# A change to a kernel

A Trainium2 kernel in raw Bass. Each change is traced through the code before it is run; then its result is given, and at the end why.

## The inputs

From the reference program:

~~~python
kernel_name = 'mk_metaformer_d2_conv_nchw384_r4_8709e0'
~~~

The reference program's inputs, by name, type and shape:

~~~text
x: float32 [4, 96, 56, 56]
L0_conv_w_v: float32 [96, 1, 3, 3]
L0_conv_b_v: float32 [96]
L0_conv_w_q: float32 [96, 1, 3, 3]
L0_conv_b_q: float32 [96]
L0_conv_w_k: float32 [96, 1, 3, 3]
L0_conv_b_k: float32 [96]
L0_conv_w_off1: float32 [96, 1, 3, 3]
L0_conv_b_off1: float32 [96]
L0_conv_ln_g: float32 [96]
L0_conv_ln_b: float32 [96]
L0_conv_w_off2: float32 [2, 96]
L0_conv_w_out: float32 [96, 96]
L0_ffn_gate_w: float32 [96, 4]
L0_ffn_gate_b: float32 [4]
L0_ffn_w1: float32 [4, 96, 384]
L0_ffn_b1: float32 [4, 384]
L0_ffn_w2: float32 [4, 384, 96]
L0_ffn_b2: float32 [4, 96]
L1_conv_w77: float32 [96, 1, 7, 7]
L1_conv_b77: float32 [96]
L1_conv_w53: float32 [96, 1, 5, 3]
L1_conv_b53: float32 [96]
L1_conv_w35: float32 [96, 1, 3, 5]
L1_conv_b35: float32 [96]
L1_conv_w7w: float32 [96, 1, 1, 7]
L1_conv_w7h: float32 [96, 1, 7, 1]
L1_conv_w5w: float32 [96, 1, 1, 5]
L1_conv_w5h: float32 [96, 1, 5, 1]
L1_ffn_gate_w: float32 [96, 4]
L1_ffn_gate_b: float32 [4]
L1_ffn_w1: float32 [4, 96, 384]
L1_ffn_b1: float32 [4, 384]
L1_ffn_w2: float32 [4, 384, 96]
L1_ffn_b2: float32 [4, 96]
~~~

## The kernel

This version passes the check below. Parts that the changes do not touch are left out, as marked.

~~~python
import math
from collections import namedtuple
from contextlib import ExitStack
import concourse.bass as bass
from concourse import mybir
F32 = mybir.dt.float32
F32R = mybir.dt.float32r
I32 = mybir.dt.int32
U32 = mybir.dt.uint32
ALU = mybir.AluOpType
ACT = mybir.ActivationFunctionType
AX_X = mybir.AxisListType.X
NB, C, SIDE = 4, 96, 56
PIX = SIDE * SIDE
KSIDE = SIDE // 2
POINTS = KSIDE * KSIDE
E, HID = 4, 384
SCALE = 32 ** -0.5
SUB = 2 * SIDE
NSUB = 4
TILE = NSUB * SUB
TILES = PIX // TILE
SUBS = TILES * NSUB
CHUNKS = E * HID // 128
CPE = HID // 128
G = 3
Q = 4
QPIX = PIX // Q
QROWS = SIDE // Q
QPTS = POINTS // Q
HPTS = QPTS // 2
GQ = 2 * Q
VBLK = QPIX // SUB
YCOL = QPIX // 2
PAD_A, PAD_C = 1, 3
ROWS_A = QROWS + 2 * PAD_A
CG = 6
CGROUPS = C // CG
# ... lines 39 to 41 left out
K_IN, K_OUT = CG * BAND, CG * QROWS
XCOLS = BANDS * SIDE
T_OWN, T_PIX, T_ATT = 4, 5, 7
FILLS = CGROUPS // 2
FILL_STEP, FILL_CHUNK, FILL_PITCH, FILL_MM = 4, 2, 7, 3
LN_C_EPS, LN_T_EPS, TOPK_EPS = 1e-6, 1e-5, 1e-9
LN_EPS = {"c": LN_C_EPS, "f": LN_T_EPS}
# ... lines 49 to 55 stand in the diff
NORM_SLOT = {0: ("a", 2), 1: ("c", 0), 2: ("a", 3), 3: ("c", 1), 4: ("c", 2), 5: ("c", 3)}
ATTN_SLOT = {2: 0, 3: 2}
CONV_SLOT = [1, 3, 4, 5]
LEAD = 15
START_JOBS = {0: [("a0", 0), ("a0", 1)], 1: [("a0", 2), ("a0", 3)], 2: [("a0", 4), ("a0", 5)],
# ... lines 61 to 68 stand in the diff
for _slot, _p in STEPS:
    if _slot < 0:
        _todo = [(what[0], int(what[1]), tile) for what, tile in START_JOBS.get(_p, [])]
    elif _p <= 2:
# ... lines 73 to 85 left out
for _i, _step in enumerate(STEPS):
    LATE[_step] = [job for job in JOBS[STEPS[_i - 1]] if job.place == 1] if _i > 0 else []
# ... lines 88 to 104 stand in the diff
        if 0 <= i < FILLS * FILL_PITCH:
            return b, i // FILL_PITCH, i % FILL_PITCH
    return None, None, None
def metaformer_kernel(nc, a, out):
    with ExitStack() as ctx:
# ... lines 110 to 113 left out
        def sem(name):
            return ctx.enter_context(nc.semaphore(name))
        def scratch(name, shape):
            return nc.dram_tensor(name, shape, F32, kind="Internal").ap()
        norm = {"a": scratch("norm_a", (NB, C, (SIDE + 2 * PAD_A) * SIDE)),
                "c": scratch("norm_c", (NB, SIDE + 2 * PAD_C, C, SIDE))}
        pad = {"a": PAD_A, "c": PAD_C}
        x_in = a["x"].rearrange("b c h w -> b c (h w)")
        x_attn = scratch("x_attn", (NB + 1, C, PIX))[1:NB + 1]
# ... lines 123 to 129 stand in the diff
        ln_src = {"a": x_in, "c": x_ffn0}
        ffn_src = [(x_attn, x_conv)[l][b] for l, b in FFN]
# ... lines 132 to 135 left out
        zeros = sb("zeros", [128, PAD_C * SIDE])
# ... lines 137 to 195 left out
        xq = x_mem[:, 0:G * ROWS_A * SIDE].rearrange("p (g n) -> p g n", g=G)
        xt = x_mem[0:K_IN, :].rearrange("p (r g x) -> p r g x", g=CGROUPS, r=BANDS)
        vq_mem = sb("vq_mem", [128, 2 * G * QPIX])
        value = vq_mem[:, 0:G * QPIX].rearrange("p (g n) -> p g n", g=G)
        query = vq_mem[:, G * QPIX:2 * G * QPIX].rearrange("p (g n) -> p g n", g=G)
        kon_mem = sb("kon_mem", [128, 2 * G * QPTS + 4 * 2 * G * 128])
        key = kon_mem[:, 0:G * QPTS].rearrange("p (g n) -> p g n", g=G)
        off = kon_mem[:, G * QPTS:2 * G * QPTS].rearrange("p (g n) -> p g n", g=G)
# ... lines 204 to 208 left out
        pixels = pix_mem[0:SUB, :]
        v_tok = pixels[:, 0:VBLK * Q * C].rearrange("p (q j c) -> p q j c", j=VBLK, q=Q)
# ... lines 211 to 225 left out
        m2 = sb("m2", [128, G, Q * C])
        rows_w = m2[0:32, :, :].rearrange("p g n -> p (g n)")[:, 0:CONV_W]
        res_mem = sb("res_mem", [128, CGROUPS * XCOLS])
        x_res = res_mem[0:C, 0:PIX]
# ... lines 230 to 237 left out
        h_ps = [bank(f"h_ps{i}") for i in range(H_BANKS)]
        y_ps = [bank(f"y_ps{i}") for i in range(Y_BANKS)]
        lt_ps, lb_ps, lg_ps, at_ps = bank("lt_ps"), bank("lb_ps"), bank("lg_ps"), bank("at_ps")
# ... lines 241 to 244 left out
        taps_spread = sem("taps_spread")
# ... lines 246 to 252 stand in the diff
        wc_done = sem("wc_done")
# ... lines 254 to 270 left out
        norm_st = {(k, b, i): sem(f"norm_st_{k}{b}{i}") for k in "ac" for b in range(NB) for i in range(2)}
# ... lines 272 to 285 left out
        xq_ld = sem("xq_ld")
        a_step = sem("a_step")
        at_full = sem("at_full")
        at_free = sem("at_free")
# ... lines 290 to 295 left out
        values_st = sem("values_st")
# ... lines 297 to 299 left out
        attn_st = [sem(f"attn_st{q}") for q in range(Q)]
        acc_ld = [sem(f"acc_ld{i}") for i in range(PARTS)]
        xt_ld = sem("xt_ld")
        conv_st = [sem(f"conv_st{b}") for b in range(NB)]
# ... lines 304 to 310 stand in the diff
        at_order = [("attn", 0), ("attn", 1), ("attn", 2), ("gen", 0), ("conv", 0), ("attn", 3), ("gen", 1),
                    ("conv", 1), ("conv", 2), ("conv", 3)]
# ... lines 313 to 327 stand in the diff
                at = FILL_STEP * CHUNKS + FILL_CHUNK + FILL_PITCH * (FILLS // PARTS * (piece + 1) - 1) + 5
                ahead, p = divmod(at // CHUNKS, TILES)
                CONV_STORE[CONV_SLOT[b] + ahead, p] = b, piece
                ACC_LOAD[CONV_SLOT[b], 3 + piece] = b, piece
        def norm_stores(norm, parity, tiles=TILES):
            return 16 * sum(job.norm == norm and job.n % 2 == parity and job.tile < tiles for job in PLACED)
        def f_count(job):
            return TILES * job.image + job.tile
        def ring(tau):
# ... lines 337 to 342 stand in the diff
            sp.dma_start(ident[:, :], a["c_ident"]).then_inc(ident_ld, 16)
            sp.wait_ge(pool_set, 2)
            def zero_pads(k):
                n = pad[k] * SIDE
                for edge in range(2):
                    if k == "a":
                        dst = norm[k][:, :, edge * (n + PIX):edge * (n + PIX) + n].rearrange("b c n -> c b n")
                    else:
                        rows = slice(edge * (PAD_C + SIDE), edge * (PAD_C + SIDE) + PAD_C)
                        dst = norm[k][:, rows].rearrange("b y c x -> b (y c x)").rearrange("b (c n) -> c b n", c=C)
                    sp.dma_start(dst, zeros[0:C, 0:n].unsqueeze(1).broadcast_to([C, NB, n])).then_inc(pads_done[k], 16)
            def const(dst, src):
                sp.dma_start(dst, src).then_inc(const_ld, 16)
# ... lines 356 to 368 left out
            def load_norm(n):
# ... lines 370 to 377 left out
                else:
                    u = job.image
                    src = ffn_src[u]
# ... lines 381 to 386 left out
                sp.dma_start(ln_x[n % 2][:, :], src[:, tile_cols(job.tile)]).then_inc(ln_loaded[n % 2], 16)
            def store_norm(job):
                if job.kind == "c":
                    k, b = job.norm
                    at = job.tile * TILE + pad[k] * SIDE
                    sp.wait_ge(ln_moved, job.n + 1)
                    if k == "a":
                        dst, src = norm[k][b][:, at:at + TILE], ln_cm[job.n % 2][:, :]
                    else:
# ... lines 396 to 402 stand in the diff
                    sp.wait_ge(a_step, A_ALL * b)
# ... lines 404 to 413 stand in the diff
                    if b == 0:
                        sp.wait_ge(pads_done["c"], 16 * 2)
                    else:
                        sp.wait_ge(at_free, AT["conv", b - 1] + FILLS)
                for i in range(2):
                    sp.wait_ge(norm_st["c", b, i], norm_stores(("c", b), i, BAND_TILES[r]))
# ... lines 420 to 439 left out
            def load_acc(b, part):
                if part == 0:
                    sp.wait_ge(ffn_st[SLOT[0, b]], 16 * TILES)
                    if b % 2 == 0:
                        sp.wait_ge(at_free, AT["attn", b + b // 2] + AT_USES)
                    else:
                        for q in range(Q):
                            sp.wait_ge(attn_st[q], 16 * NB)
# ... lines 448 to 452 left out
            def store_conv(b, part):
                sp.wait_ge(at_free, AT["conv", b] + FILLS // PARTS * (part + 1))
# ... lines 455 to 457 left out
            def load_taps():
                sp.wait_ge(wc_done, 1)
                with nc.allow_non_contiguous_dma("small"):
                    sp.dma_start(wc_dram.rearrange("(g c) n -> c g n", g=G), w_c[0::Q]).then_inc(wc_st, 16)
                    sp.dma_start(bc_dram.rearrange("(g c) -> c g", g=G), b_c[0::Q, 0]).then_inc(wc_st, 16)
# ... lines 463 to 469 left out
                            .then_inc(toep_ld, 16)
# ... lines 471 to 484 stand in the diff
                sp.dma_start(x_attn[b][:, cols], x_res[:, cols]).then_inc(attn_st[q], 16)
            load_norm(0)
            load_norm(1)
# ... lines 488 to 543 stand in the diff
                if u is not None:
# ... lines 545 to 556 left out
        def _(act):
            act.sem_inc(gelu_done, H_BANKS)
            def load(dst, src):
                act.dma_start(dst, src).then_inc(taps_ld, 16)
# ... lines 561 to 601 left out
            def take_off(b, h):
                full(b, AT_OFF + h)
                act.copy(off_t[:, h, :], at_ps[0:HPTS, 0:G * 128]).then_inc(at_free, 1)
            def take_value(b, j):
                full(b, AT_VAL + j)
                act.copy(v_tok[:, :, j, :].rearrange("p q c -> p c q"),
                         at_ps[0:SUB, 0:G * 128].rearrange("p (c q) -> p c q", q=Q)).then_inc(at_free, 1)
            def take_key(b, h):
                full(b, AT_KEY + h)
                act.copy(key_t[:, h, :], at_ps[0:HPTS, 0:G * 128]).then_inc(at_free, 1)
            def take_kv(b):
# ... lines 613 to 618 left out
                ins.then_inc(at_free, 1)
            def take_m2(b, g):
                full(b, AT_M2 + g)
                act.copy(m2[:, g, :], at_ps[:, 0:Q * C]).then_inc(at_free, 1)
# ... lines 623 to 625 left out
            def tanh_pos(b):
                act.wait_ge(o_step, O_STEPS * b + 10)
                act.activation(o_pos[:, :, :], o_pos[:, :, :], ACT.Tanh).then_inc(o_tanh, 1)
# ... lines 629 to 631 left out
            def take_gates(u):
# ... lines 633 to 635 left out
                act.copy(g_tr[:, :], lg_ps[0:SE, 128:128 + SUB]).then_inc(g_moved, 1)
# ... lines 637 to 660 stand in the diff
                        act.wait_ge(h_full, CHUNKS * k + c + 1)
                        act.wait_ge(hid_used, CHUNKS * k + c + 1)
                        act.activation(hidden[c % HID_RING][:, :], h_ps[c % H_BANKS][:, 0:TILE], ACT.Gelu,
# ... lines 664 to 669 left out
                    for job in JOBS[slot, p]:
                        if slot < 0 and c == LEAD_APPLY[job.place] or slot >= 0 and c == APPLY and job.place == 0:
# ... lines 672 to 678 stand in the diff
                    if p == 0 and c == 3 and u is not None:
                        take_gates(u)
                if (slot, p) == (-1, 2):
                    act.wait_ge(taps_spread, 1)
                    act.copy(all_w[:, :], at_ps[:, 0:CONV_W]).then_inc(taps_set, 1)
        N_CONST, N_TAPS = const_count[0], taps_count[0]
        @block.gpsimd
        def _(pool):
            pool.memset(zeros[:, :], 0.0).then_inc(pool_set, 1)
# ... lines 688 to 692 left out
            def scale_rows(job):
# ... lines 694 to 697 left out
                pool.tensor_tensor(ln_rstd[n % 2][:, :], ln_ve[n % 2][:, :], minus_half[0:SUB, 0:NSUB], ALU.pow)\
                    .then_inc(ln_scale, 1)
            def scale_off(b):
                pool.wait_ge(o_var, b + 1)
# ... lines 702 to 736 stand in the diff
                    pe.matmul(at_ps[:, 0:C], w_out_q[:, g * 128:(g + 1) * 128], ident[0:C, 0:C],
                              start=True, stop=True).then_inc(wexp_ps, 1)
                pe.wait_ge(wexp_done, G)
            def turn_in(job):
# ... lines 741 to 744 left out
                for s in range(NSUB):
                    last = pe.transpose(lt_ps[0:SUB, s * C:(s + 1) * C], ln_x[n % 2][:, s * SUB:(s + 1) * SUB],
                                        ident[0:C, 0:C])
                last.then_inc(ln_turned, 1)
            def turn_back(job):
# ... lines 750 to 755 left out
                last.then_inc(ln_back, 1)
            def scores(job):
# ... lines 758 to 765 left out
                last.then_inc(scored, 1)
            def second(k, l, c):
                e, j = c // CPE, c % CPE
                pe.wait_ge(gelu_done, H_BANKS + CHUNKS * k + c + 1)
# ... lines 770 to 773 left out
            def first(k, l, c):
                pe.wait_ge(gelu_done, CHUNKS * k + c + 1)
# ... lines 776 to 780 left out
            def use(b, i):
                if AT["attn", b] + i > 0:
                    pe.wait_ge(at_free, AT["attn", b] + i)
            def turn(b, i, src, width):
                use(b, i)
                for g in range(G):
                    last = pe.transpose(at_ps[0:width, g * 128:(g + 1) * 128], src(g), ident[:, :])
                last.then_inc(at_full, 1)
            def turn_off(b, h):
                if h == 0:
# ... lines 791 to 796 stand in the diff
                    pe.wait_ge(a_step, A_ALL * b + A_TAPS)
                turn(b, AT_KEY + h, lambda g: key[:, g, h * HPTS:(h + 1) * HPTS], HPTS)
            def keys_values(b):
                pe.wait_ge(val_done, b + 1)
                use(b, AT_KV)
                for g in range(G):
                    for h in range(2):
                        last = pe.matmul(at_ps[:, g * 128:(g + 1) * 128], val_t[:, h, g * 128:(g + 1) * 128],
                                         key_t[:, h, g * 128:(g + 1) * 128], start=(h == 0), stop=(h == 1))
                last.then_inc(at_full, 1)
            def times_w_out(b, g):
                use(b, AT_M2 + g)
                pe.matmul(at_ps[:, 0:Q * C], kv[:, g, :], w_exp[:, g, :], start=True, stop=True)\
                    .then_inc(at_full, 1)
            def times_query(b, i):
# ... lines 812 to 829 stand in the diff
                        keys_values(b)
                    elif M2_CHUNK <= c < M2_CHUNK + G:
# ... lines 832 to 837 stand in the diff
                             ident[0:SUB, 0:SUB]).then_inc(g_turned, 1)
            def make_toeplitz(n, i):
                pe.wait_ge(at_free, AT["gen", n] + i)
# ... lines 841 to 844 left out
                for j, ro in enumerate(rows):
                    last = pe.matmul(at_ps[0:K_IN, j * CGROUPS * 7:(j + 1) * CGROUPS * 7],
                                     pick[:, CG * (QROWS - 1 - ro):CG * (QROWS - 1 - ro) + K_IN], taps_cd[:, :],
                                     start=True, stop=True)
                last.then_inc(at_full, 1)
            def conv_fill(b, f, i):
                if i == 0:
                    pe.wait_ge(at_free, AT["conv", b] + f)
                    if f == 0:
                        pe.wait_ge(xt_ld, 16 * BANDS * (b + 1))
                for n in range(FILL_MM * i, min(14, FILL_MM * (i + 1))):
# ... lines 856 to 858 left out
                    last = pe.matmul(ps[:, :, x0:x1], toep(g, dx), xt[:, :, g, x0 + dx - 3:x1 + dx - 3],
                                     start=(n % 7 == 0), stop=(n % 7 == 6))
                    if n == 13:
# ... lines 862 to 871 stand in the diff
                        first(TILES * u + p, FFN[u][0], c)
# ... lines 873 to 877 left out
                    for job in JOBS[slot, p]:
                        if c == TURN_IN[job.place]:
                            turn_in(job)
                        if c == (BACK if slot >= 0 else LEAD_BACK) and job.place == 0:
# ... lines 882 to 888 stand in the diff
                    if (slot, p) in GEN_STEP and c in (3, 5, 7, 9):
# ... lines 890 to 902 left out
        def _(dve):
# ... lines 904 to 984 left out
            def sum_residual(u, m):
# ... lines 986 to 992 left out
                dve.tensor_tensor(ffn_out[:, :], part[:, 0, :], res[:, :], ALU.add).then_inc(summed, 1)
            def taps3(out_ap, in_ap, n, g, base, at, step, stride):
                side = SIDE // stride
                rows_in = in_ap.rearrange("p (r x) -> p r x", x=SIDE)
                rows_out = out_ap.rearrange("p (r x) -> p r x", x=side)
                order = [(0, 1)] + [(dy, dx) for dy in range(3) for dx in range(3) if (dy, dx) != (0, 1)]
                done = []
                for i, (dy, dx) in enumerate(order):
                    x0 = 1 if dx == 0 else 0
                    x1 = side - 1 if dx == 2 and stride == 1 else side
                    c0 = stride * x0 + dx - 1
                    nr = QROWS // stride
                    src = rows_in[:, dy:dy + stride * (nr - 1) + 1:stride, c0:c0 + stride * (x1 - x0 - 1) + 1:stride]
                    dst = rows_out[:, :, x0:x1]
                    w = w_a[:, n, g, dy * 3 + dx:dy * 3 + dx + 1]
                    def op(i=i, src=src, dst=dst, w=w):
                        if i == 0:
                            ins = dve.tensor_scalar(dst, src, w, b_a[:, n, g:g + 1], ALU.mult, ALU.add)
                        else:
                            dve.wait_ge(a_step, base + at + step * (i - 1) + 1)
                            ins = dve.scalar_tensor_tensor(dst, src, w, dst, ALU.mult, ALU.add)
                        ins.then_inc(a_step, 1)
                    done.append(op)
                return done
# ... lines 1017 to 1033 stand in the diff
                for g0, groups, part_t in toep_parts[n:]:
                    src = at_ps[0:K_IN, 0:rows * CGROUPS * 7].rearrange("p (r t) -> p t r", r=rows)[
# ... lines 1036 to 1040 left out
                ins.then_inc(at_free, 1)
            def add_fill(b, f):
                dve.wait_ge(at_full, AT["conv", b] + f + 1)
# ... lines 1044 to 1048 left out
                ins.then_inc(at_free, 1)
# ... lines 1050 to 1057 left out
            def add_y(b, i):
                if i == 0:
# ... lines 1060 to 1066 stand in the diff
                link = chain(b, 0)
                v = off_t[:, :, :].rearrange("p h (c q) -> p h q c", q=Q)
# ... lines 1069 to 1075 left out
                dve.tensor_scalar(o_ve[:, :], o_mv[:, :, 1], LN_T_EPS, None, ALU.add).then_inc(o_var, 1)
            def apply_off(b):
# ... lines 1078 to 1102 left out
            def positions(b):
# ... lines 1104 to 1110 left out
                link(dve.tensor_scalar(o_fl[:, :, :], o_fl[:, :, :], 0.0, float(SIDE - 2), ALU.max, ALU.min))
                dve.tensor_tensor(o_w[:, :, :], o_pos[:, :, :], o_fl[:, :, :], ALU.subtract)
# ... lines 1113 to 1119 stand in the diff
                    ins = dve.tensor_tensor(o_cw[:, k, :], wy[:, 0, :], wx[:, 1, :], ALU.mult)
                link(ins)
            def sample_row(b, r):
                full = [HPTS, GQ, C]
                total = off_t[:, :, :].rearrange("p h n -> p (h n)").rearrange("p (g c) -> p g c", c=C)
                n = [VAL_STEPS * b + 3 * r]
                def corner(k):
                    return corner_pairs[:, r, :, k * C:(k + 1) * C]
                def weight(k):
                    return o_cw[:, 2 * r + k, :].unsqueeze(2).broadcast_to(full)
                def link(ins):
                    ins.then_inc(val_step, 1)
                    n[0] += 1
                    dve.wait_ge(val_step, n[0])
                dve.wait_ge(gathered[r], 16 * GQ * (b + 1))
                for k in range(2):
                    to = total if 2 * r + k == 0 else o_n[:, :, :]
                    link(dve.tensor_tensor(to, corner(k), weight(k), ALU.mult))
                    if 2 * r + k == 3:
                        vt = val_t[:, :, :].rearrange("p h (c q) -> p h q c", q=Q)
                        dve.tensor_tensor(vt, total.rearrange("p (h q) c -> p h q c", h=2),
                                          o_n[:, :, :].rearrange("p (h q) c -> p h q c", h=2), ALU.add)\
                            .then_inc(val_done, 1)
                    elif 2 * r + k > 0:
                        link(dve.tensor_tensor(total, total, o_n[:, :, :], ALU.add))
# ... lines 1145 to 1186 left out
            ORDER = ("normalize0", "combine0", "split_late", "combine1", "normalize1", "combine2", "split0", "scores",
                     "combine3", "gates", "sum", "sum_experts", "sum_residual", "end")
            READY = dict(normalize0=2.4, combine0=3.95, split_late=4.2, combine1=6.95, normalize1=7.8, combine2=9.95,
                         split0=10.0, scores=10.6, combine3=12.95, gates=13, sum=13, sum_experts=13, sum_residual=13,
# ... lines 1191 to 1200 stand in the diff
                        done = ((first - slot) * TILES + FILL_STEP - p) * CHUNKS + FILL_CHUNK + FILL_PITCH * f + 4.9
                        names = [m for m in ORDER if READY[m] >= done]
                        if 0 <= done < CHUNKS and names[0] == name:
# ... lines 1204 to 1217 stand in the diff
                    here |= {"combine0", "combine1", "combine2", "combine3", "sum", "sum_experts", "sum_residual"}
                if 0 in jobs:
# ... lines 1220 to 1245 stand in the diff
                    if name == "normalize0" and 0 in jobs:
                        normalize(jobs[0])
                    if name == "normalize1" and 1 in jobs:
# ... lines 1249 to 1286 left out
    for name, value in {**inputs, **_constants()}.items():
# ... lines 1288 to 1294 left out
~~~

## The check

Each version is built for the chip and then run in the instruction-level simulator with its race detector on. The run must end, and the outputs must be finite and agree with the reference within bounds. A version can fail by a data race, a semaphore race, a deadlock, NaN or inf, wrong values, a read of memory that it has not written, or a refusal by the build. The simulator fills memory that was never written with NaN and refuses most reads of bytes that still belong to an earlier tile.

## Change 1, to the kernel above

~~~diff
--- before.py
+++ after.py
@@ -49,7 +49,6 @@
 PARTS = 4
 HID_RING, H_BANKS, Y_BANKS = 4, 2, 2
 XRING = 8
-QUARTER_TILES = 4
 FFN = [(0, 0), (0, 1), (0, 2), (1, 0), (0, 3), (1, 1), (1, 2), (1, 3)]
 SLOTS = len(FFN)
 SLOT = {image: u for u, image in enumerate(FFN)}
@@ -61,8 +60,8 @@
               3: [("a0", 6), ("a1", 0)], 4: [("a1", 1), ("a1", 2)], 5: [("a1", 3), ("a1", 4)],
               6: [("a1", 5), ("a1", 6)], 11: [("f0", 0), ("f0", 1)], 12: [("f0", 2), ("f0", 3)],
               13: [("f0", 4), ("f0", 5)], 14: [("f0", 6), ("a2", 0)]}
-START_ATTN = {4: (0, 0), 5: (0, 1), 6: (0, 2), 7: (0, 3), 8: (0, 4), 9: (0, 5), 10: (0, 6),
-              11: (1, 0), 12: (1, 1), 13: (1, 2), 14: (1, 3)}
+START_ATTN = {4: [(0, 0)], 5: [(0, 1)], 6: [(0, 2)], 7: [(0, 3)], 8: [(0, 4)], 9: [(1, 0), (0, 5)], 10: [(1, 1), (0, 6)],
+              11: [(1, 2)], 12: [(1, 3)]}
 STEPS = [(-1, p) for p in range(LEAD)] + [(slot, p) for slot in range(SLOTS) for p in range(TILES)]
 Job = namedtuple("Job", "n place kind image tile norm step")
 JOBS, PLACED = {}, []
@@ -88,17 +87,17 @@
 GATE_STEP = {(-1, LEAD - 1): 0, **{(slot, TILES - 1): slot + 1 for slot in range(SLOTS - 1)}}
 def ffn_slot(slot):
     return slot if slot >= 0 else None
-def attn_stage(slot, p):
+def attn_stages(slot, p):
     if slot < 0:
-        return START_ATTN.get(p, (None, None))
+        return START_ATTN.get(p, [])
     if slot == 0 and p < 3:
-        return 1, p + 4
+        return [(1, p + 4)]
     for b, first in ATTN_SLOT.items():
         if slot == first and p >= 3:
-            return b, p - 3
+            return [(b, p - 3)]
         if slot == first + 1 and p < 3:
-            return b, p + 4
-    return None, None
+            return [(b, p + 4)]
+    return []
 def conv_chunk(slot, p, c):
     for b, first in enumerate(CONV_SLOT):
         i = ((slot - first) * TILES + p - FILL_STEP) * CHUNKS + c - FILL_CHUNK
@@ -123,7 +122,7 @@
         x_ffn0 = scratch("x_ffn0", (NB + 1, C, PIX))[1:NB + 1]
         x_conv = scratch("x_conv", (NB + 1, C, PIX))[1:NB + 1]
         x_out = out.rearrange("b c h w -> b c (h w)")
-        value_pairs = [scratch(f"value_pairs{b}", (PIX, 2, C)) for b in range(NB)]
+        value_pairs = [scratch(f"value_pairs{b}", (PIX + 1, 2, C)) for b in range(NB)]
         wc_dram = scratch("wc_dram", (C, 49))
         bc_dram = scratch("bc_dram", (C,))
         gates_dram = scratch("gates_dram", (SLOTS + 1, E * PIX))[1:SLOTS + 1]
@@ -246,7 +245,7 @@
         taps_set = sem("taps_set")
         w1_split = sem("w1_split")
         pool_set = sem("pool_set")
-        pads_done = {k: sem(f"pads_done_{k}") for k in "ac"}
+        pads_done = {k: sem(f"pads_done_{k}") for k in "acv"}
         wexp_ps = sem("wexp_ps")
         w_out_spread = sem("w_out_spread")
         wexp_done = sem("wexp_done")
@@ -304,7 +303,7 @@
         A_TAPS, Q_TAPS = G * 27, G * 9
         A_ALL = A_TAPS + Q_TAPS
         AT_USES = 2 + VBLK + 2 + 1 + G + 2 * Q
-        AT_OFF, AT_VAL, AT_KEY, AT_KV, AT_M2, AT_Y = 0, 2, 2 + VBLK, 4 + VBLK, 5 + VBLK, 5 + VBLK + G
+        AT_VAL, AT_OFF, AT_KEY, AT_KV, AT_M2, AT_Y = 0, VBLK, 2 + VBLK, 4 + VBLK, 5 + VBLK, 5 + VBLK + G
         GEN_RO = 4
         GEN = -(-QROWS // GEN_RO)
         GEN_STEP = {(1, 3): 0, (3, 3): 1}
@@ -313,15 +312,17 @@
         at_size = {"attn": AT_USES, "gen": GEN, "conv": FILLS}
         AT = {user: sum(at_size[kind] for kind, _ in at_order[:i]) for i, user in enumerate(at_order)}
         O_STEPS, G_STEPS, VAL_STEPS = 19, 12, 6
-        A_FIRST = G * 18
+        A_VAL, A_FIRST = G * 9, G * 18
         TURNS, KEY_TURNS = 2, 5
-        KV_CHUNK, M2_CHUNK, Y_CHUNK = 0, 1, 4
+        KV_CHUNK, M2_CHUNK, Y_CHUNK = 1, 2, 5
+        Q_ROUNDS = {3: (0, 3), 4: (3, 9)}, {4: (0, 5), 5: (5, 8), 6: (8, 9)}
         TURN_IN = 1, 6
         APPLY, BACK, MOVE, SCORES = 6, 7, 8, 9
         LATE_APPLY, LATE_BACK, LATE_MOVE, LATE_SCORES = 1, 2, 3, 5
         LEAD_APPLY, LEAD_BACK, LEAD_MOVE, LEAD_SCORES, LEAD_LATE_MOVE = (3, 8), 8, 9, 10, 4
         const_count, taps_count = [0], [0]
         BAND_TILES = [3, 4, 6, 7]
+        QUARTER_TILES = [2, 4, 6, 7]
         CONV_STORE, ACC_LOAD = {}, {}
         for b in range(NB):
             for piece in range(PARTS):
@@ -337,6 +338,8 @@
             return slice(tau % XRING * TILE, tau % XRING * TILE + TILE)
         def tile_cols(m):
             return slice(m * TILE, (m + 1) * TILE)
+        def y_bank(b, i):
+            return h_ps[i % 2] if b == 0 else at_ps
         block = ctx.enter_context(nc.Block())
         @block.sync
         def _(sp):
@@ -396,7 +399,7 @@
                         dst = norm[k][b][at // SIDE:(at + TILE) // SIDE].rearrange("y c x -> c y x")
                         src = ln_cm[job.n % 2][:, :].rearrange("c (y x) -> c y x", x=SIDE)
                     sp.dma_start(dst, src).then_inc(norm_st[k, b, job.n % 2], 16)
-            def load_quarters(b):
+            def load_quarter(b, q):
                 if b == 0:
                     sp.wait_ge(pads_done["a"], 16 * 2)
                 else:
@@ -404,10 +407,9 @@
                 if b == 3:
                     sp.wait_ge(at_free, AT["conv", 0] + FILLS)
                 for i in range(2):
-                    sp.wait_ge(norm_st["a", b, i], norm_stores(("a", b), i))
-                src = norm["a"][b].rearrange("(g c) n -> c g n", g=G)
-                for q in range(Q):
-                    sp.dma_start(xq[q::Q], src[:, :, q * QPIX:q * QPIX + ROWS_A * SIDE]).then_inc(xq_ld, 16)
+                    sp.wait_ge(norm_st["a", b, i], norm_stores(("a", b), i, QUARTER_TILES[q]))
+                sp.dma_start(xq[q::Q], norm["a"][b].rearrange("(g c) n -> c g n", g=G)[
+                    :, :, q * QPIX:q * QPIX + ROWS_A * SIDE]).then_inc(xq_ld, 16)
             def load_band(b, r):
                 if r == 0:
                     sp.wait_ge(a_step, A_ALL * (3 if b == 0 else NB))
@@ -471,14 +473,11 @@
                     sp.wait_ge(pool_set, 5)
                     at = CG * (QROWS - 1)
                     sp.dma_start(pick[:, at:at + CG * 7], a["c_ident"][0:CG * 7, 0:CG * 7]).then_inc(pick_ld, 16)
-            def store_values(b):
-                sp.wait_ge(at_free, AT["attn", b] + AT_VAL + VBLK)
-                v = pixels[:, 0:Q * VBLK * C].rearrange("p (s c) -> p s c", c=C)
-                for dst, src in ((value_pairs[b][:, 0].rearrange("(s p) c -> p s c", p=SUB), v),
-                                 (value_pairs[b][SUB - 1:PIX - 1, 1].rearrange("(s p) c -> p s c", p=SUB),
-                                  v[:, 1:]),
-                                 (value_pairs[b][0:SUB - 1, 1], v[1:SUB, 0])):
-                    sp.dma_start(dst, src).then_inc(values_st, 16)
+            def store_values(b, j):
+                sp.wait_ge(at_free, AT["attn", b] + AT_VAL + j + 1)
+                for side in range(2):
+                    sp.dma_start(value_pairs[b][1 - side:PIX + 1 - side, side].rearrange(
+                        "(q j p) c -> j p q c", q=Q, p=SUB)[j], v_tok[:, :, j, :]).then_inc(values_st, 16)
             def store_attn(b, q):
                 sp.wait_ge(at_free, AT["attn", b] + AT_Y + 2 * (q + 1))
                 cols = slice(q * QPIX, (q + 1) * QPIX)
@@ -488,56 +487,66 @@
             zero_pads("a")
             for (slot, p), after in zip(STEPS, STEPS[1:] + [None]):
                 u = ffn_slot(slot)
-                b, stage = attn_stage(slot, p)
+                stages = {stage: b for b, stage in attn_stages(slot, p)}
                 jobs = {job.place: job for job in JOBS[slot, p]}
                 coming = {job.place: job for job in JOBS.get(after, [])}
                 conv = CONV_SLOT.index(slot) if slot in CONV_SLOT else None
-                if stage == 6:
-                    store_attn(b, 0)
+                if 6 in stages:
+                    store_attn(stages[6], 0)
                 if 0 in coming:
                     load_norm(coming[0].n)
-                if stage == 0 and b == 0:
-                    load_quarters(b)
+                if slot < 0 and p in (2, 3):
+                    load_quarter(0, p - 2)
+                if 0 in stages:
+                    for q in range(2 if slot < 0 and p == 4 else 0, Q if slot < 0 else 3):
+                        load_quarter(stages[0], q)
                 for job in LATE[slot, p]:
                     store_norm(job)
+                if 0 in stages and slot >= 0:
+                    load_quarter(stages[0], 3)
                 if u is not None and p == 0:
                     sp.wait_ge(gates_st[u], 16)
                     load_gates(u, 0, 0)
                     load_gates(u, 0, 1)
                     load_res(u, 0)
-                if stage == 0 and b > 0:
-                    load_quarters(b)
                 if p == 2 and conv is not None:
                     load_band(conv, 0)
                     load_band(conv, 1)
                 if p == 3 and conv is not None:
                     load_band(conv, 3)
-                if stage == 4:
+                if 4 in stages:
+                    b = stages[4]
                     for q in range(Q):
                         if b > 0:
                             sp.wait_ge(attn_st[q], 16 * b)
                     sp.dma_start(x_res[:, :], x_in[b]).then_inc(xres_ld, 16)
                 if u is not None and p < TILES - 1:
                     load_gates(u, p + 1, 0)
-                if stage == 6:
-                    store_attn(b, 1)
+                if 6 in stages:
+                    store_attn(stages[6], 1)
                 if slot < 0 and 1 in coming:
                     load_norm(coming[1].n)
+                if 2 in stages:
+                    for j in range(3):
+                        store_values(stages[2], j)
                 if 0 in jobs:
                     store_norm(jobs[0])
                 if p == 2 and conv is not None:
                     load_band(conv, 2)
-                if stage == 6:
-                    store_attn(b, 2)
+                if 6 in stages:
+                    store_attn(stages[6], 2)
                 if slot >= 0 and 1 in coming:
                     load_norm(coming[1].n)
-                if stage == 2:
-                    store_values(b)
-                if stage == 6:
-                    store_attn(b, 3)
-                if (slot, p) == (-1, 2):
+                if 2 in stages:
+                    for j in range(3, VBLK):
+                        store_values(stages[2], j)
+                if 6 in stages:
+                    store_attn(stages[6], 3)
+                if (slot, p) == (-1, 4):
                     load_constants()
                 if (slot, p) == (-1, 7):
+                    for image in range(NB):
+                        sp.dma_start(value_pairs[image][0, 0:1], zeros[0:1, 0:C]).then_inc(pads_done["v"], 16)
                     zero_pads("c")
                 if (slot, p) == (0, 5):
                     load_taps()
@@ -637,24 +646,23 @@
                 act.wait_ge(g_moved, u + 1)
                 act.dma_start(gates_dram[u].rearrange("(s t) -> s t", t=SUB), g_tr[:, :]).then_inc(gates_st[u], 16)
             def attention(b, stage, c):
-                if stage == 2 and c >= TURNS:
-                    if c < TURNS + 2:
-                        take_off(b, c - TURNS)
-                    elif c < TURNS + 2 + VBLK:
-                        take_value(b, c - TURNS - 2)
-                if stage == 3 and c == 1:
+                if stage == 2 and TURNS <= c < TURNS + VBLK:
+                    take_value(b, c - TURNS)
+                if stage == 2 and TURNS + VBLK <= c < TURNS + VBLK + 2:
+                    take_off(b, c - TURNS - VBLK)
+                if stage == 3 and c == 7:
                     gelu_off(b)
-                if stage == 3 and c in (KEY_TURNS, KEY_TURNS + 1):
+                if stage == 4 and c == 0:
+                    tanh_pos(b)
+                if stage == 4 and c in (KEY_TURNS, KEY_TURNS + 1):
                     take_key(b, c - KEY_TURNS)
-                if stage == 3 and c == 8:
-                    tanh_pos(b)
                 if stage == 6 and c == KV_CHUNK:
                     take_kv(b)
                 if stage == 6 and M2_CHUNK <= c < M2_CHUNK + G:
                     take_m2(b, c - M2_CHUNK)
             for slot, p in STEPS:
                 u = ffn_slot(slot)
-                b, stage = attn_stage(slot, p)
+                stages = attn_stages(slot, p)
                 for c in range(CHUNKS):
                     if u is not None:
                         k, l = TILES * u + p, FFN[u][0]
@@ -672,7 +680,7 @@
                             apply(job)
                         if c == (MOVE if slot >= 0 else LEAD_MOVE) and job.place == 0:
                             move(job)
-                    if b is not None:
+                    for b, stage in stages:
                         attention(b, stage, c)
                     if (slot, p) in GATE_STEP and c == 10:
                         exp_scores(GATE_STEP[slot, p])
@@ -702,35 +710,37 @@
                 pool.tensor_tensor(o_rstd[:, :], o_ve[:, :], minus_half[0:HPTS, :], ALU.pow).then_inc(o_scale, 1)
             def gather(b, first, last):
                 pool.wait_ge(o_index, b + 1)
-                pool.wait_ge(values_st, 48 * (b + 1))
+                pool.wait_ge(values_st, 16 * 2 * VBLK * (b + 1))
+                pool.wait_ge(pads_done["v"], 16 * NB)
                 for i in range(first, last):
                     r, g = i // GQ, i % GQ
                     pool.indirect_dma_start(
                         corner_pairs[:, r, g, :], None,
-                        value_pairs[b][0:PIX - 1].rearrange("n i c -> n (i c)"),
+                        value_pairs[b][0:PIX].rearrange("n i c -> n (i c)"),
                         bass.IndirectOffsetOnAxis(ap=o_idx[:, r, g:g + 1], axis=0)).then_inc(gathered[r], 16)
             for slot, p in STEPS:
-                b, stage = attn_stage(slot, p)
+                stages = attn_stages(slot, p)
                 jobs = {job.place: job for job in JOBS[slot, p]}
                 if 0 in jobs:
                     scale_rows(jobs[0])
-                if stage == 2:
-                    scale_off(b)
-                if stage == 4:
-                    gather(b, 0, 5)
-                if stage == 5:
-                    gather(b, 10, 2 * GQ)
+                stages = {stage: b for b, stage in stages}
+                if 3 in stages:
+                    scale_off(stages[3])
+                if 4 in stages:
+                    gather(stages[4], 0, 5)
+                if 5 in stages:
+                    gather(stages[5], 10, 2 * GQ)
                 if 1 in jobs:
                     scale_rows(jobs[1])
-                if stage == 4:
-                    gather(b, 5, 10)
+                if 4 in stages:
+                    gather(stages[4], 5, 10)
         @block.tensor
         def _(pe):
             pe.sem_inc(hid_used, HID_RING)
             pe.wait_ge(ident_ld, 16)
             def spread_w_out():
                 pe.wait_ge(w_out_spread, 1)
-                pe.wait_ge(taps_set, 1)
+                pe.wait_ge(at_free, AT["attn", 0] + AT_KEY)
                 for g in range(G):
                     if g > 0:
                         pe.wait_ge(wexp_done, g)
@@ -791,6 +801,8 @@
                     pe.wait_ge(a_step, A_ALL * b + A_FIRST)
                 turn(b, AT_OFF + h, lambda g: off[:, g, h * HPTS:(h + 1) * HPTS], HPTS)
             def turn_value(b, j):
+                if j == 0:
+                    pe.wait_ge(a_step, A_ALL * b + A_VAL)
                 turn(b, AT_VAL + j, lambda g: value[:, g, j * SUB:(j + 1) * SUB], SUB)
             def turn_key(b, h):
                 if h == 0:
@@ -812,18 +824,17 @@
                 if i == 0:
                     pe.wait_ge(a_step, A_ALL * (b + 1))
                 q, h = i // 2, i % 2
-                use(b, AT_Y + i)
+                use(b, AT_Y + max(0, i - (b == 0)))
                 for g in range(G):
-                    last = pe.matmul(at_ps[0:C, 0:YCOL], m2[:, g, q * C:(q + 1) * C],
+                    last = pe.matmul(y_bank(b, i)[0:C, 0:YCOL], m2[:, g, q * C:(q + 1) * C],
                                      query[:, g, h * YCOL:(h + 1) * YCOL], start=(g == 0), stop=(g == G - 1))
                 last.then_inc(at_full, 1)
             def attention(b, stage, c):
-                if stage == 2 and c >= TURNS:
-                    if c < TURNS + 2:
-                        turn_off(b, c - TURNS)
-                    elif c < TURNS + 2 + VBLK:
-                        turn_value(b, c - TURNS - 2)
-                if stage == 3 and c in (KEY_TURNS, KEY_TURNS + 1):
+                if stage == 2 and TURNS <= c < TURNS + VBLK:
+                    turn_value(b, c - TURNS)
+                if stage == 2 and TURNS + VBLK <= c < TURNS + VBLK + 2:
+                    turn_off(b, c - TURNS - VBLK)
+                if stage == 4 and c in (KEY_TURNS, KEY_TURNS + 1):
                     turn_key(b, c - KEY_TURNS)
                 if stage == 6:
                     if c == KV_CHUNK:
@@ -832,6 +843,8 @@
                         times_w_out(b, c - M2_CHUNK)
                     elif Y_CHUNK <= c < Y_CHUNK + 2 * Q:
                         times_query(b, c - Y_CHUNK)
+                        if c == CHUNKS - 1:
+                            times_query(b, 2 * Q - 1)
             def turn_gates(u):
                 pe.wait_ge(g_step, G_STEPS * (u + 1))
                 pe.transpose(lg_ps[0:SE, 128:128 + SUB], g_s[:, :, :].rearrange("p e s -> p (e s)"),
@@ -862,10 +875,10 @@
                         last.then_inc(at_full, 1)
             for slot, p in STEPS:
                 u = ffn_slot(slot)
-                b, stage = attn_stage(slot, p)
+                stages = attn_stages(slot, p)
                 if u is not None:
                     pe.wait_ge(split, TILES * u + p + 1)
-                if (slot, p) == (-1, 4):
+                if (slot, p) == (-1, 8):
                     spread_w_out()
                 for c in range(CHUNKS):
                     if u is not None:
@@ -882,7 +895,7 @@
                             turn_back(job)
                         if c == (SCORES if slot >= 0 else LEAD_SCORES) and job.place == 0 and job.kind == "f":
                             scores(job)
-                    if b is not None:
+                    for b, stage in stages:
                         attention(b, stage, c)
                     if p == 0 and c == 2 and u is not None:
                         turn_gates(u)
@@ -1017,17 +1030,22 @@
             def attn_taps(b, stage):
                 base = A_ALL * b
                 srcs = [xq[:, g, 0:ROWS_A * SIDE] for g in range(G)]
-                if stage == 0:
-                    lists = [taps3(value[:, g, :], srcs[g], 0, g, base, g, 2, 1) for g in range(2)]
-                elif stage == 1:
-                    lists = [taps3(value[:, 2, :], srcs[2], 0, 2, base, 18, 4, 1)]
-                    lists += [taps3(off[:, g, :], srcs[g], 2, g, base, 19 + g, 4, 2) for g in range(G)]
-                elif stage == 2:
+                q0, q1 = Q_ROUNDS[b > 0].get(stage, (0, 0))
+                lists, more = [], []
+                if stage < 2:
+                    lists = [taps3(value[:, g, :], srcs[g], 0, g, base, g, 2, 1)[0 if stage == 0 else 6:6 if stage == 0 else 9]
+                             for g in range(2)]
+                if stage == 1:
+                    more = taps3(value[:, 2, :], srcs[2], 0, 2, base, 18, 1, 1)
+                if stage == 2:
+                    lists = [taps3(off[:, g, :], srcs[g], 2, g, base, A_VAL + g, 3, 2) for g in range(G)]
+                if stage == 3:
                     lists = [taps3(key[:, g, :], srcs[g], 1, g, base, A_FIRST + g, 3, 2) for g in range(G)]
-                else:
-                    lists = [taps3(query[:, g, :], srcs[g], 3, g, base, A_TAPS + g, 3, 1)[3 * (stage - 3):3 * (stage - 2)]
-                             for g in range(G)]
-                return [op for some in zip(*lists) for op in some]
+                    more = [op for some in zip(*[taps3(query[:, g, :], srcs[g], 3, g, base, A_TAPS + g, 3, 1)[q0:q1]
+                                                 for g in range(G)]) for op in some]
+                if stage > 3:
+                    lists = [taps3(query[:, g, :], srcs[g], 3, g, base, A_TAPS + g, 3, 1)[q0:q1] for g in range(G)]
+                return [op for some in zip(*lists) for op in some] + more
             def spread_taps(n, i):
                 dve.wait_ge(at_full, AT["gen", n] + i + 1)
                 rows = min(QROWS - i * GEN_RO, GEN_RO)
@@ -1060,7 +1078,7 @@
                     dve.wait_ge(xres_ld, 16 * (b + 1))
                 dve.wait_ge(at_full, AT["attn", b] + AT_Y + i + 1)
                 cols = slice(i * YCOL, (i + 1) * YCOL)
-                dve.tensor_tensor(x_res[:, cols], at_ps[0:C, 0:YCOL], x_res[:, cols], ALU.add).then_inc(at_free, 1)
+                dve.tensor_tensor(x_res[:, cols], y_bank(b, i)[0:C, 0:YCOL], x_res[:, cols], ALU.add).then_inc(at_free, 1)
             def norm_off(b):
                 base = AT["attn", b]
                 dve.wait_ge(at_free, base + AT_OFF + 2)
@@ -1113,7 +1131,7 @@
                 link(dve.scalar_tensor_tensor(o_idf[:, :], o_fl[:, 0, :], float(SIDE), o_fl[:, 1, :],
                                               ALU.mult, ALU.add))
                 link(dve.tensor_scalar(o_u[:, :, :], o_w[:, :, :], -1.0, 1.0, ALU.mult, ALU.add))
-                for k, d in enumerate((0, SIDE)):
+                for k, d in enumerate((1, SIDE + 1)):
                     ins = dve.tensor_scalar(o_idx[:, k, :], o_idf[:, :], float(d), None, ALU.add)
                 ins.then_inc(o_index, 1)
                 for k, (wy, wx) in enumerate(((o_u, o_u), (o_u, o_w), (o_w, o_u), (o_w, o_w))):
@@ -1191,10 +1209,12 @@
                          end=14)
             TAPS_BEFORE = dict(normalize0=3, combine0=3, split_late=0, combine1=9, normalize1=6, combine2=1, split0=0,
                                scores=1, combine3=8, gates=0, sum=1, sum_experts=0, sum_residual=0, end=4)
-            BESIDE = {(2, "combine1"): norm_off, (2, "combine2"): apply_off, (3, "combine0"): offsets,
-                      (3, "combine2"): positions}
-            Y_BEFORE = {"combine0": 0, "split_late": 0, "combine1": 2, "normalize1": 4, "combine2": 5, "combine3": 7,
-                        "end": 8}
+            none = dict.fromkeys(ORDER, 0)
+            TAPS_OF = {0: dict(none, normalize1=4, combine2=6, combine3=8, end=6), 6: dict(none, normalize0=1),
+                       2: dict(none, normalize0=3, combine0=3, combine1=9, normalize1=6)}
+            BESIDE = {(2, "combine3"): norm_off, (3, "combine0"): apply_off, (3, "normalize1"): offsets,
+                      (4, "normalize0"): positions}
+            Y_BEFORE = {"combine1": (0,), "normalize1": (1, 2), "combine2": (3, 4), "combine3": (5, 6), "end": (7,)}
             def fills_before(slot, p, name):
                 for f in range(FILLS):
                     for b, first in enumerate(CONV_SLOT):
@@ -1204,14 +1224,16 @@
                             add_fill(b, f)
             for slot, p in STEPS:
                 u = ffn_slot(slot)
-                b, stage = attn_stage(slot, p)
+                stages = attn_stages(slot, p)
                 jobs = {job.place: job for job in JOBS[slot, p]}
                 late = [job for job in LATE[slot, p] if job.kind == "f"]
-                ops = attn_taps(b, stage) if b is not None and stage < 6 else []
+                by_stage = {stage: b for b, stage in stages}
+                ops = [op for b, stage in stages for op in attn_taps(b, stage)]
                 if (slot, p) == (-1, 4):
                     dve.wait_ge(taps_set, 1)
+                if (slot, p) == (-1, 8):
                     prepare_weights()
-                if ops and stage == 0 and b == 3:
+                if by_stage.get(0) == 3:
                     dve.wait_ge(conv_st[0], 16 * CG * PARTS)
                 here = {"end"}
                 if u is not None:
@@ -1220,26 +1242,29 @@
                     here.add("normalize0")
                 if 1 in jobs:
                     here.add("normalize1")
-                share = [TAPS_BEFORE[name] if name in here else 0 for name in ORDER]
+                before = TAPS_BEFORE
+                for stage in by_stage:
+                    if stage in TAPS_OF and ops and (slot >= 0 or stage == 2):
+                        before = TAPS_OF[stage]
+                share = [before[name] if name in here else 0 for name in ORDER]
                 at = 0
                 for i, name in enumerate(ORDER):
                     till = len(ops) * sum(share[:i + 1]) // sum(share)
-                    if at == 0 and till > 0 and stage == 0:
-                        dve.wait_ge(xq_ld, 16 * Q * (b + 1))
+                    if at == 0 and till > 0 and 0 in by_stage:
+                        dve.wait_ge(xq_ld, 16 * Q * (by_stage[0] + 1))
                     for op in ops[at:till]:
                         op()
                     at = till
-                    if (stage, name) in BESIDE:
-                        BESIDE[stage, name](b)
-                    if stage == 5 and name == "combine0":
-                        sample_row(b, 0)
-                    if stage == 5 and name == "combine3":
-                        sample_row(b, 1)
-                    if stage == 6 and name in Y_BEFORE:
-                        for y in range(Y_BEFORE[name] - 2 if name != "combine2" and name != "end" else
-                                       Y_BEFORE[name] - 1, Y_BEFORE[name]):
-                            if y >= 0:
-                                add_y(b, y)
+                    for b, stage in stages:
+                        if (stage, name) in BESIDE:
+                            BESIDE[stage, name](b)
+                        if stage == 5 and name == "combine1":
+                            sample_row(b, 0)
+                        if stage == 5 and name == "combine3":
+                            sample_row(b, 1)
+                    if 6 in by_stage:
+                        for y in Y_BEFORE.get(name, ()):
+                            add_y(by_stage[6], y)
                     fills_before(slot, p, name)
                     if (slot, p) in GEN_STEP and name in ("split_late", "combine1", "normalize1", "combine2"):
                         spread_taps(GEN_STEP[slot, p], ("split_late", "combine1", "normalize1", "combine2").index(name))
~~~

### Trace

1. Hunks in order.
 - QUARTER_TILES moves from a scalar to [2,4,6,7].
 - START_ATTN becomes lists and overlaps (1,0)/(0,5) at lead p=9 and (1,1)/(0,6) at p=10.
 - attn_stage becomes attn_stages.
 - value_pairs gains a row. pads_done gains "v".
 - AT_VAL/AT_OFF swap; A_VAL, Q_ROUNDS and the chunk constants change. y_bank uses h_ps for b=0.
 - SP: load_quarter per q, store_values per j, zeros into row 0 of value_pairs, load_constants at (-1,4).
 - ACT: value before off; gelu at stage 3 c=7, tanh at stage 4 c=0, keys in stage 4.
 - Pool: scale_off at stage 3, new values_st count, gather over 0:PIX.
 - PE: spread_w_out at (-1,8), A_VAL wait, times_query changes.
 - DVE: tap lists, index +1, prepare_weights at (-1,8), shares, BESIDE, Y_BEFORE.

2. Quarter loads. Tiles are 8 rows. Quarter 0 reads image rows -1..14, so 2 tiles; quarter 1 rows 13..28, 4 tiles; quarter 2 rows 27..42, 6 tiles; quarter 3 all 7. At lead p=2, a0 tile 1 was stored by LATE at p=1. At p=3, tile 3 was stored at p=2. At p=4, tile 5 was stored at p=3 and tile 6 in iteration 3. No needed store follows its wait on SP. For b=2 at (0,3), quarter 3 comes after the LATE store, as tile 6 needs.

3. Can the wait for tile 0 on norm_st["a",0,0] be met by tile 2's increments, as its store is already issued? The Trainium skill's DMA page warns of exactly that for two DMAs in flight. Tile 2 reuses ln_cm[0], and store_norm waits `ln_moved >= n+1`. Moving job n+2 overwrites bytes that store n reads, so it must wait for that store; the line of `move` is left out and unchanged. Nothing printed makes two same-parity stores overlap.

4. Tap counts. Stage 0: 2×6=12 ops. Stage 1: 2×3=6, then value 2 with at=18, step 1: op i waits base+18+i, exactly its predecessor. Total 27=A_VAL. Off runs 27..54=A_FIRST, key 54..81=A_TAPS, query 81..108. For b=0, query rounds 0:3 then 3:9; for b>0, 0:5, 5:8, 8:9. All nine rounds occur once.

5. Shares: can sum(share) be 0? Stage 2 at lead p=6 and p=11 has both jobs, so 3+6. Stage 6 in a slot has only normalize0=1, needing a place-0 job at p=2. In slot 0, x_attn[1] is stored only at (0,2), so its norm jobs must be a2's at p≤2; the placement lines are partly left out, but six a2 tiles fit there two per step. No zero is shown.

6. value_pairs. Side 0 puts pixel n at row n+1; side 1 at row n. Row m is (pixel m-1, pixel m), so index base+1 gives (base, base+1). Base is at most 54·56+54=3078; +57 is 3135, inside 0:3136. Row 0 side 0 is written by zeros; row 3136 side 1 is outside the gather view. The rearrange gives [112,4,96] for each j, as v_tok[:,:,j,:]. values_st increments 2·7 DMAs of 16, matching `16 * 2 * VBLK * (b + 1)`. Pads wait 64, four DMAs.

7. at_ps order. `use(0,0)` waits for nothing, and ACT reads taps from at_ps at (-1,2). The removed taps_set wait on PE is replaced: turn_value waits a_step ≥ 27, and DVE reached it only after `dve.wait_ge(taps_set, 1)` at (-1,4). Values take c=2..8 (uses 0..6), off c=9,10 (7,8). spread_w_out waits at_free ≥ 9=AT_KEY, then wexp_done ≥ G before turn_key at c=5. Those orders hold.

8. y_bank. For b=0, i=0 and 1 wait AT_Y, i=2 waits AT_Y+1, i=7 AT_Y+6: each waits for add_y(i-2), the last reader of its bank. DVE reads one h bank while PE writes the other. Can `first` at (0,0) overwrite h_ps before add_y(7) without a wait? PE's turn_value for b=1 at (-1,11) waits at_free ≥ AT["attn",1], so all eight reads are done. For b>0, PE waits for add_y(i-1) in at_ps.

9. Deadlock in stage 6. PE at c=11 issues queries 6 and 7, 7 waiting on add_y(6). add_y(5),(6) run at the head of "combine3", before that combine waits on second(11). Queries 3,4 come at c=8,9, ahead of combine2 (9.95); 1,2 at c=6,7. SP's first store_attn now waits until normalize1; the loads that DVE needs before that are of earlier iterations, as far as printed. No cycle appears.

10. Offset chain. norm_off at stage 2 combine3 waits AT_OFF+2 from ACT c=10; scale_off at stage 3 follows scale_rows(job 0), which normalize0 feeds, and apply_off is at combine0. gelu at c=7 precedes the place-1 apply at lead c=8, while offsets sits before normalize1's work. tanh at c=0 precedes positions at normalize0, and Pool's gather follows. Order of DVE chain steps is unchanged, so 10 in tanh_pos still matches.

11. Overlapped images. Value of b=1 is written at p=9; norm_off(0) waited at_free past all value and off turns. Loading xq for b=1 waits a_step 108, reached at p=8. Key for b=1 is written at p=12 and query at (0,0), both after add_y(7). v_tok is rewritten at p=11, after AT_USES frees, hence after gather and sampling of b=0. x_res for b=1 waits attn_st. f0 tiles 0 and 1 load after stores of quarters 0 and 1.

12. Late constants. load_constants is now at (-1,4), prepare_weights at (-1,8), after apply_off and offsets at p=7. Do these read constants behind a wait in prepare_weights only? Their operands and waits are left out, as are aliases of the weight staging. The printed lines show no such read; this stays a residual risk.

13. Weighing: counts, indices and slot orders agree, and no certain fault appears. The riskiest new access is the b=0 product in h_ps, closed by the at_free wait at b=1's first turn before `first` starts. The forecast is a pass, with remaining doubt on the moved constants.

Verdict before the run: it passes the check (chance of passing: 73 in 100).

### Result

The version passed the check.

## Why change 1 passed

A near version deadlocked:

~~~text
DeadlockException: Deadlock detected!
simulate(): machine quiescent with 20 timeline(s) still parked — deadlock:
  core 0 I-12606: parked on SemWait { wait: SyncWait { sync_type: semaphore, id: 179, ant_name: Some("at_free"), wait_mode: sem_ge_imm, wait_value: Some(9), wait_reg: None }, receive_overhead_ns: 7 }
  core 0 I-160: parked on SemWait { wait: SyncWait { sync_type: semaphore, id: 128, ant_name: Some("ln_moved"), wait_mode: sem_ge_imm, wait_value: Some(14), wait_reg: None }, receive_overhead_ns: 0 }
[cut]
~~~

From that version to this one (the hunks that bear on the fault; 3 others are left out):

~~~diff
--- before.py
+++ after.py
@@ -1207,5 +1210,7 @@
             TAPS_BEFORE = dict(normalize0=3, combine0=3, split_late=0, combine1=9, normalize1=6, combine2=1, split0=0,
                                scores=1, combine3=8, gates=0, sum=1, sum_experts=0, sum_residual=0, end=4)
-            TAPS_FIRST = dict(TAPS_BEFORE, normalize0=0, combine0=0, combine1=0, normalize1=4, combine2=6, combine3=8)
+            none = dict.fromkeys(ORDER, 0)
+            TAPS_OF = {0: dict(none, normalize1=4, combine2=6, combine3=8, end=6), 6: dict(none, normalize0=1),
+                       2: dict(none, normalize0=3, combine0=3, combine1=9, normalize1=6)}
             BESIDE = {(2, "combine3"): norm_off, (3, "combine0"): apply_off, (3, "normalize1"): offsets,
                       (4, "normalize0"): positions}
@@ -1238,5 +1243,8 @@
                 if 1 in jobs:
                     here.add("normalize1")
-                before = TAPS_FIRST if 0 in by_stage and slot >= 0 else TAPS_BEFORE
+                before = TAPS_BEFORE
+                for stage in by_stage:
+                    if stage in TAPS_OF and ops and (slot >= 0 or stage == 2):
+                        before = TAPS_OF[stage]
                 share = [before[name] if name in here else 0 for name in ORDER]
                 at = 0
~~~

The change is most fragile in stage 2. The DVE must issue all 27 offset taps before `norm_off`. `norm_off` waits `at_free >= base + AT_OFF + 2`, which is 9 for image 0. Those frees follow `turn_off` on PE, which waits `A_ALL * b + A_FIRST`, 54 taps.

At lead p=6, `here` holds normalize0, normalize1 and end. The new `TAPS_OF[2]` gives shares 3, 6, 0. That is 9 taps, then all 27, before `(2, "combine3"): norm_off`. Inside a slot the shares 3, 3, 9, 6 also finish at normalize1.

The near version used `TAPS_BEFORE` there, because its `TAPS_FIRST` applied only to stage 0 in a slot. Shares 3, 6, 4 of 13 leave 18 taps issued at normalize1 and 9 for "end", behind `norm_off`. The DVE then waits for frees that need its own later taps.

The message's `at_free` wait for 9 is likely that DVE wait. `spread_w_out` has the same value, but PE would stop earlier, at `turn_off`. The `ln_moved` wait for 14 is likely SP's store of job 13, placed second at p=6, whose move ACT never reached. The deciding rule comes from the code: an in-order DVE program must not wait on a result of its own later instructions.

On a chip. No chip run of this version is shown, and a pass in the simulator leaves that open.

The trace in hindsight. The forecast was right, but no step closed the place where the near version broke. Step 5 tested only whether sum(share) is 0, with "3+6" for stage 2. Step 10 placed `norm_off` at combine3 and its wait at AT_OFF+2, without asking whether all 27 taps come earlier. Together those two facts give the answer: 27 by normalize1. Step 13 instead ranked the `h_ps` product as riskiest.



Step 3 rested on the left-out `move`, step 5 partly on left-out placement, step 9 on "as far as printed", and step 12 on left-out operands. The pass settles, for this checker, the doubts about the moved constants, zero shares and a stage 6 cycle.

To carry over. When a producer's instructions are spread by shares over named points of one in-order engine, and a consumer's wait sits at one of those points, compute how many producers are issued before it, for each set of active points. A nonzero share sum is not enough.
